# A change to a kernel

A Trainium2 kernel in raw Bass. Each change is traced through the code before it is run; then its result is given, and at the end why.

## The inputs

From the reference program:

~~~python
kernel_name = 'mk_recurrent_d2_jaxref_r8_695a0a'
~~~

The reference program's inputs, by name, type and shape:

~~~text
L0_attn_x: float32 [8, 512, 128]
L0_attn_Wq: float32 [128, 128]
L0_attn_Wk: float32 [128, 128]
L0_attn_Wv: float32 [128, 128]
L0_attn_Wo: float32 [128, 128]
L0_attn_bo: float32 [128]
L0_attn_gamma: float32 [128]
L0_attn_beta: float32 [128]
L0_ffn_router_w: float32 [8, 128]
L0_ffn_w1: float32 [8, 512, 128]
L0_ffn_b1: float32 [8, 512]
L0_ffn_w2: float32 [8, 128, 512]
L0_ffn_b2: float32 [8, 128]
L1_attn_Wqkv: float32 [384, 128]
L1_attn_bqkv: float32 [384]
L1_attn_Wd: float32 [128, 128]
L1_attn_bd: float32 [128]
L1_ffn_w_g: float32 [128, 8]
L1_ffn_c_fc: float32 [8, 128, 512]
L1_ffn_c_proj: float32 [8, 512, 128]
~~~

## The kernel

This version passes the check below. Parts that the changes do not touch are left out, as marked.

~~~python
from contextlib import ExitStack
from itertools import count
import concourse.bass as bass
import numpy as np
from concourse import mybir
P = 128
B, L, D = 8, 512, 128
T = B * L
NT = T // P
LT = L // P
E, H = 8, 512
HC = H // P
NH = 16
HD = D // NH
BH = B * NH
CAP = 1280
GROUP = 4
OWN = 8
PRODS = 4
RING = 32
# ... lines 21 to 25 left out
ROWS = len(K_PARTS) * HD
PAD = P // 2 - ROWS
EPS = 1e-5
BIG = -2.0 ** 100
F32 = mybir.dt.float32
# ... lines 31 to 39 stand in the diff
        self.eng, self.sem, self.n = eng, sem, 0
    def __call__(self, ins):
        self.n += 1
        ins.then_inc(self.sem, 1)
        self.eng.wait_ge(self.sem, self.n)
def tensors(nc, ctx):
    sems, stage = [], next(STAGES)
    def sb(name, shape, dt=F32):
        return ctx.enter_context(nc.sbuf_tensor(name, shape, dt))
    def sem(name):
        sems.append(nc.alloc_semaphore(f"{name}_{stage}"))
        return sems[-1]
    def clear():
        if sems:
            nc.clear_and_free_semaphores(sems)
# ... lines 55 to 61 stand in the diff
        stats = sb(name + "stats", [P, NT, 6])
        mv = sb(name + "mv", [P, NT, 2])
        rstd = sb(name + "rstd", [P, NT])
        x_in = [sem(f"{name}x_in{g}") for g in range(B)]
        dve_done, xn_ready = sem(name + "dve_done"), sem(name + "xn_ready")
# ... lines 67 to 72 stand in the diff
                for g in range(B):
                    sp.dma_start(x[:, g * G:(g + 1) * G, :],
                                 x_dram[g].rearrange("(t p) d -> p t d", p=P)).then_inc(x_in[g], 16)
            if loads:
                loads(sp)
        @block.vector
        def _(dve):
            link = Chain(dve, dve_done)
            def statistics(g):
                s = slice(g * G, (g + 1) * G)
                if x_dram is not None:
                    dve.wait_ge(x_in[g], 16)
# ... lines 85 to 90 left out
                nc.vector.tensor_scalar(rstd[:, s], mv[:, s, 1], EPS, None, ALU.add).then_inc(var_ready, 1)
            def scale(g):
                dve.wait_ge(std_ready, g + 1)
                s = slice(g * G, (g + 1) * G)
                link(nc.vector.reciprocal(rstd[:, s], rstd[:, s]))
                for t in range(g * G, (g + 1) * G):
                    last = nc.vector.tensor_scalar(xn[:, t, :], x[:, t, :], mv[:, t, 0:1], rstd[:, t:t + 1],
                                                   ALU.subtract, ALU.mult)
                last.then_inc(xn_ready, 1)
# ... lines 100 to 105 left out
        def _(pe):
# ... lines 107 to 110 left out
            for g in range(B):
# ... lines 112 to 116 left out
                last.then_inc(turned, 1)
# ... lines 118 to 121 left out
        def _(act):
            def root(g):
                act.wait_ge(var_ready, g + 1)
                nc.scalar.activation(rstd[:, g * G:(g + 1) * G], rstd[:, g * G:(g + 1) * G], ACT.Sqrt).then_inc(std_ready, 1)
            root(0)
            for g in range(B):
                if g + 1 < B:
# ... lines 129 to 135 stand in the diff
        eq, eqT = sb("eq", [P, LT, P]), sb("eqT", [P, L])
        v = sb("v", [P, LT, P])
        ctxT, cw = sb("ctxT", [P, P]), sb("cw", [P, P])
        neg_kmax, ksum, rk = sb("neg_kmax", [P, 1]), sb("ksum", [P, 2]), sb("rk", [P, 1])
# ... lines 140 to 142 left out
        k_exp, q_exp, v_copy = sem("k_exp"), sem("q_exp"), sem("v_copy")
        k_turned, q_turned, k_copied, q_copied = sem("k_turned"), sem("q_turned"), sem("k_copied"), sem("q_copied")
        ctx_mm, ctx_copied, cw_mm, cw_copied = sem("ctx_mm"), sem("ctx_copied"), sem("cw_mm"), sem("cw_copied")
        var_ready, std_ready = sem("yvar_ready"), sem("ystd_ready")
# ... lines 147 to 152 stand in the diff
                if b >= 1:
                    pe.wait_ge(k_exp, b)
                nc.tensor.matmul(ps_k[:, :], wk[:, :], xnT[:, b * L:(b + 1) * L], start=True, stop=True).then_inc(k_mm, 1)
                if b >= 1:
# ... lines 157 to 163 left out
            pe.wait_ge(w_in, 16 * 7)
# ... lines 165 to 206 left out
        def _(act):
            for b in range(B):
# ... lines 209 to 227 left out
                for t in range(LT):
                    last = nc.scalar.activation(eq[:, t, :], ps_qv[t // 2][:, (t % 2) * 256:(t % 2) * 256 + P], ACT.Exp,
                                                bias=neg_qmax[:, t:t + 1], accum_out=qsum[:, b % 2, t:t + 1])
# ... lines 231 to 238 left out
        def _(dve):
            link = Chain(dve, dve_done)
# ... lines 241 to 262 left out
            for b in range(B):
# ... lines 264 to 274 left out
                nc.vector.tensor_scalar(cw[:, :], ps_c[:, P:2 * P], rk[:, 0:1], float(D) ** -0.5, ALU.mult,
                                        ALU.mult).then_inc(cw_copied, 1)
# ... lines 277 to 286 left out
                link(nc.vector.tensor_tensor(y, y, row(0), ALU.add))
                for t in range(LT):
                    last = nc.vector.bn_stats(stats[:, t, :], y[:, t, :])
                link(last)
                for t in range(LT):
                    last = nc.vector.bn_aggr(mv[:, b * LT + t, :], stats[:, t, :])
                link(last)
# ... lines 294 to 311 stand in the diff
        logit = sb(name + "logit", [P, NT, E])
        top = sb(name + "top", [P, NT, 8])
        idx = sb(name + "idx", [P, NT, 8], U32)
        idxf = sb(name + "idxf", [P, 2, NT])
        oh = sb(name + "oh", [P, 2, E, NT])
        wt = sb(name + "wt", [P, 2, NT])
        gap = sb(name + "gap", [P, NT])
        cw2 = sb(name + "cw2", [P, E, NT])
        cwT = sb(name + "cwT", [P, 2, P])
        totals = sb(name + "totals", [P, 2, E, NT])
        before = sb(name + "before", [P, 2, E, NT])
        oh_ready = sem(name + "oh_ready")
        gap_ready, gap_exp, dve_done = sem(name + "gap_ready"), sem(name + "gap_exp"), sem(name + "dve_done")
        ranks_mm, cw_ready, cw_turned = sem(name + "ranks_mm"), sem(name + "cw_ready"), sem(name + "cw_turned")
        cw_copied, cw_out = sem(name + "cw_copied"), sem(name + "cw_out")
        block = ctx.enter_context(nc.Block())
        iota8, ones, upper, ident = const["iota8"], const["ones"], const["upper"], const["ident"]
        @block.sync
        def _(sp):
            if loads:
                loads(sp)
            if cwT_dram is not None:
                sp.wait_ge(cw_copied, 1)
                for h in range(2):
                    sp.dma_start(cwT_dram.rearrange("(h e) (t p) -> h (e t) p", h=2, p=P)[h],
                                 cwT[:, h, :]).then_inc(cw_out, 16)
                sp.wait_ge(cw_out, 32)
        @block.tensor
        def _(pe):
            if capacity:
                pe.wait_ge(oh_ready, 1)
                ohf = oh[:, :, :, :].rearrange("p k e t -> p (k e t)")
# ... lines 344 to 352 left out
        def _(act):
            act.wait_ge(gap_ready, 1)
            nc.scalar.activation(gap[:, :], gap[:, :], ACT.Exp).then_inc(gap_exp, 1)
        @block.vector
        def _(dve):
            link = Chain(dve, dve_done)
# ... lines 359 to 370 left out
            last.then_inc(oh_ready, 1)
            dve.wait_ge(oh_ready, 1)
            dve.wait_ge(gap_exp, 1)
# ... lines 374 to 376 left out
            if capacity:
                flat = "p k e t -> p (k e t)"
                dve.wait_ge(ranks_mm, 1)
# ... lines 380 to 387 left out
                link(nc.vector.tensor_tensor(before[:, :, :, :].rearrange(flat), before[:, :, :, :].rearrange(flat), bank[1][:, :], ALU.add))
                link(nc.vector.scalar_tensor_tensor(out=oh[:, :, :, :].rearrange(flat), in0=before[:, :, :, :].rearrange(flat),
                                                    scalar=float(capacity), in1=oh[:, :, :, :].rearrange(flat),
                                                    op0=ALU.is_lt, op1=ALU.mult))
            link(nc.vector.tensor_tensor(cw2[:, :, :], oh[:, 0, :, :], wt[:, 0:1, :].broadcast_to([P, E, NT]), ALU.mult))
            link(nc.vector.tensor_tensor(cw[:, :, :], oh[:, 1, :, :], wt[:, 1:2, :].broadcast_to([P, E, NT]), ALU.mult))
            nc.vector.tensor_tensor(cw[:, :, :], cw[:, :, :], cw2[:, :, :], ALU.add).then_inc(cw_ready, 1)
# ... lines 395 to 518 stand in the diff
        self.nc, self.xnT, self.acc, self.cw, self.h = nc, xnT, acc, cw, hidden
        self.w1_dram, self.w2_dram = w1_dram, w2_dram
        self.up_banks, self.down_bank = up_banks, down_bank
        self.w1 = [sb(f"step_w1_{i}", [P, H]) for i in range(2)]
        self.w2 = [sb(f"step_w2_{i}", [P, HC, D]) for i in range(2)]
        self.term = sb("step_term", [P, 2, LT, D])
        self.w_in = [sem(f"step_w_in{i}") for i in range(2)]
        self.up_mm, self.gelu_done, self.down_mm = sem("step_up_mm"), sem("step_gelu"), sem("step_down_mm")
        self.term_done, self.acc_done = sem("step_term"), sem("step_acc")
    def load_expert(self, sp, e):
        if e >= 2:
            sp.wait_ge(self.down_mm, (e - 1) * self.NC)
        sp.dma_start(self.w1[e % 2][:, :], self.w1_dram[e]).then_inc(self.w_in[e % 2], 16)
        sp.dma_start(self.w2[e % 2][:, :, :], self.w2_dram[e].rearrange("(c p) d -> p c d", p=P)).then_inc(self.w_in[e % 2], 16)
    def up(self, pe, k):
        e, c = divmod(k, self.NC)
        pe.wait_ge(self.w_in[e % 2], 32 * (e // 2 + 1))
        for hc in range(HC):
            if k >= 1:
                pe.wait_ge(self.gelu_done, (k - 1) * HC + hc + 1)
            self.nc.tensor.matmul(self.up_banks[hc][:, :], self.w1[e % 2][:, hc * P:(hc + 1) * P],
                                  self.xnT[:, c * L:(c + 1) * L], start=True, stop=True).then_inc(self.up_mm, 1)
    def down(self, pe, k):
        e = k // self.NC
        pe.wait_ge(self.gelu_done, (k + 1) * HC)
        if k >= 1:
            pe.wait_ge(self.term_done, k)
# ... lines 546 to 550 left out
    def gelu(self, act, k):
        if k >= 2:
            act.wait_ge(self.down_mm, k - 1)
        for hc in range(HC):
            act.wait_ge(self.up_mm, k * HC + hc + 1)
            self.nc.scalar.activation(self.h[k % 2][:, hc, :], self.up_banks[hc][:, :], ACT.Gelu).then_inc(self.gelu_done, 1)
    def weigh(self, act, k):
# ... lines 558 to 566 left out
    def add(self, pool, k):
# ... lines 568 to 575 left out
def combine(nc, name, x, s, acc, out, out_dram, stored, wait, ident, bank):
    with ExitStack() as ctx:
        sb, sem = tensors(nc, ctx)
        g = sb(name + "g", [P, 2, LT, P])
        turned, silu_done, prod_done, done = sem(name + "turned"), sem(name + "silu"), sem(name + "prod"), sem(name + "done")
        block = ctx.enter_context(nc.Block())
        @block.tensor
        def _(pe):
            for b in range(B if ident is not None else 0):
                if b >= 2:
                    pe.wait_ge(silu_done, b - 1)
                for t in range(LT):
                    last = nc.tensor.transpose(bank[b % 2][:, t * P:(t + 1) * P],
                                               acc[:, (b * LT + t) * P:(b * LT + t + 1) * P], ident[:, :])
                last.then_inc(turned, 1)
# ... lines 591 to 602 left out
        def _(dve):
            for b in range(B):
                ts = slice(b * LT, (b + 1) * LT)
                dve.wait_ge(silu_done, b + 1)
                nc.vector.tensor_tensor(g[:, b % 2, :, :], g[:, b % 2, :, :], s[:, ts, :], ALU.mult).then_inc(prod_done, 1)
                dve.wait_ge(prod_done, b + 1)
                nc.vector.tensor_tensor(out[:, ts, :], g[:, b % 2, :, :], x[:, ts, :], ALU.add).then_inc(done, 1)
        @block.sync
        def _(sp):
            for b in range(B):
                sp.wait_ge(done, b + 1)
                sp.dma_start(out_dram[b].rearrange("(t p) d -> p t d", p=P),
                             out[:, b * LT:(b + 1) * LT, :]).then_inc(stored, 16)
            if wait:
                sp.wait_ge(stored, 16 * B)
def project_qkv(nc, xnT, wT, wsT, bias, rot, w_in, bank, k_stack, q_stack, vT_dram):
    with ExitStack() as ctx:
        sb, sem = tensors(nc, ctx)
        part = sb("rot_part", [P, 2, L])
# ... lines 622 to 631 left out
        block = ctx.enter_context(nc.Block())
        @block.gpsimd
        def _(pool):
            nc.gpsimd.memset(pad[:, :], 1.0).then_inc(ones_set, 1)
# ... lines 636 to 715 left out
    bank, big, ident = w["bank"], w["big"], w["ident"]
    with ExitStack() as ctx:
        sb, sem = tensors(nc, ctx)
# ... lines 719 to 732 left out
        prod = sb("prod", [P, PRODS, P])
# ... lines 734 to 740 left out
        steps = ExpertSteps(nc, sb, sem, xnT, acc, w["L1_ffn_c_fc"], w["L1_ffn_c_proj"], w["cw"], hidden,
                            bank[3:7], bank[7])
        with nc.Block() as block:
            @block.sync
            def _(sp):
                sp.dma_start(Rb[:, 0:2, :], w["masks"]).then_inc(c_in, 16)
                for i in range(2):
                    steps.load_expert(sp, i)
            @block.vector
            def _(dve):
                nc.vector.tensor_copy(identb[:, :], ident[:, :])
                nc.vector.memset(Qmax[1][:, :, :], 0.0)
                dve.wait_ge(c_in, 16)
                nc.vector.tensor_copy(masks[:, :, :], Rb[:, 0:2, :])
            @block.gpsimd
            def _(pool):
                nc.gpsimd.memset(Qmax[0][:, :, :], 0.0)
        for I in range(-1, LT):
# ... lines 759 to 765 left out
            def _(pe):
                turn_rows(nc, A, LT - 1, ident, bank[0:2], rows_turned)
            @block.scalar
            def _(act):
                keep_rows(nc, act, Apos, LT - 1, bank[0:2], rows_turned, rows_kept)
# ... lines 771 to 773 left out
    scale = float(HD) ** -0.5
# ... lines 775 to 778 left out
        sb, sem = tensors(nc, ctx)
# ... lines 780 to 787 left out
        block = ctx.enter_context(nc.Block())
# ... lines 789 to 794 left out
            def _(pool):
                for i in range(2):
                    nc.gpsimd.memset(Qexp[i][:, :, :], 0.0)
                nc.gpsimd.memset(Apos[:, :], 1.0)
                nc.gpsimd.memset(one[:, :], 0.0).then_inc(one_cleared, 1)
                pool.wait_ge(one_cleared, 1)
                nc.gpsimd.memset(one[:, HD:HD + 1], 1.0)
# ... lines 802 to 964 left out
        last = nc.tensor.transpose(banks[d // 4][:, (d % 4) * P:(d % 4 + 1) * P], A[:, d, I * P:(I + 1) * P], ident[:, :])
# ... lines 966 to 968 left out
    rows = Apos[:, I * BH * (HD + 1):(I + 1) * BH * (HD + 1)].rearrange("p (b d) -> p d b", d=HD + 1)
# ... lines 970 to 974 left out
def solve_block(nc, I, Ed, Rb, rZ, Pn, prod, A, ident, bank, steps):
# ... lines 976 to 980 left out
    with ExitStack() as ctx:
        sb, sem = tensors(nc, ctx)
# ... lines 983 to 985 left out
        block = ctx.enter_context(nc.Block())
        t0 = I * P
        @block.sync
        def _(sp):
            if I:
                for i in range(2):
                    steps.load_expert(sp, 2 * I + i)
        @block.tensor
        def _(pe):
            def turn(g):
                if g >= 2:
                    pe.wait_ge(probs_in, (g - 1) * GROUP)
                keys = -(-(g + 1) * GROUP // 32) * 32
                for i in range(GROUP):
                    last = nc.tensor.transpose(bank[g % 2][:, i * P:i * P + keys], Ed[0:keys, :, g * GROUP + i],
                                               ident[0:keys, 0:keys])
                last.then_inc(probs_turned, 1)
# ... lines 1003 to 1010 left out
        def _(act):
            def copy(g):
                act.wait_ge(probs_turned, g + 1)
                if (g + 1) * GROUP > RING:
                    act.wait_ge(row_done, HD * ((g + 1) * GROUP - RING - 1))
                for i in range(GROUP):
                    r = g * GROUP + i
                    nc.scalar.activation(Pn[:, r % RING, 0:r + 1], bank[g % 2][:, i * P:i * P + r + 1], ACT.Copy,
                                         scale=rZ[:, r:r + 1]).then_inc(probs_in, 1)
# ... lines 1020 to 1028 left out
        def _(pool):
            def own_terms(g):
                ts = slice(t0 + g * OWN, t0 + (g + 1) * OWN)
                first = g * OWN % RING
# ... lines 1033 to 1066 left out
def project_out(nc, x, x_dram, s, w, Apos):
    bank, ident = w["bank"], w["ident"]
    with ExitStack() as ctx:
        sb, sem = tensors(nc, ctx)
        wdT, bd, aT = sb("wdT", [P, D]), sb("bd", [P, D]), sb("aT", [P, T])
        rows = sb("rows_b", [P, 2, LT, P])
        x_in, w_in, picked = sem("x_in"), sem("wd_in"), sem("picked")
        turned, copied, mm, read = sem("a_turned"), sem("a_copied"), sem("wd_mm"), sem("wd_read")
        block = ctx.enter_context(nc.Block())
        @block.sync
        def _(sp):
            sp.dma_start(wdT[:, :], w["wdT"]).then_inc(w_in, 16)
            sp.dma_start(bd[:, :], w["bd"].rearrange("(a d) -> a d", a=1).broadcast_to([P, D])).then_inc(w_in, 16)
            sp.dma_start(x[:, :, :].rearrange("p (b t) d -> p b t d", b=B),
                         x_dram.rearrange("b (t p) d -> p b t d", p=P)).then_inc(x_in, 16)
            sp.wait_ge(x_in, 16)
# ... lines 1083 to 1093 left out
        def _(pe):
# ... lines 1095 to 1102 left out
            pe.wait_ge(w_in, 32)
            for b in range(B):
# ... lines 1105 to 1109 left out
                last.then_inc(turned, 1)
# ... lines 1111 to 1114 left out
        def _(act):
            for b in range(B):
                act.wait_ge(turned, b + 1)
                nc.scalar.copy(aT[:, b * L:(b + 1) * L], bank[2 + b % 2][:, :]).then_inc(copied, 1)
        @block.vector
        def _(dve):
            dve.wait_ge(w_in, 32)
            for b in range(B):
                dve.wait_ge(mm, b + 1)
                nc.vector.tensor_tensor(s[:, b * LT:(b + 1) * LT, :], bank[b % 2][:, :].rearrange("p (t d) -> p t d", t=LT),
                                        bd[:, :].rearrange("p (a d) -> p a d", a=1).broadcast_to([P, LT, D]),
                                        ALU.add).then_inc(read, 1)
def program(nc, w, cst, out):
    with ExitStack() as ctx:
# ... lines 1129 to 1136 stand in the diff
            @block.sync
            def _(sp):
                for n, t in const.items():
                    sp.dma_start(t[:, :], cst[n]).then_inc(c_in, 16)
                for t, n in zip(wg, ("L0_rwT", "L1_ffn_w_g")):
                    sp.dma_start(t[:, :], w[n]).then_inc(c_in, 16)
                sp.wait_ge(c_in, 16 * (len(const) + 2))
        ident = const["ident"]
        xnT, cw = sb("xnT", [P, T]), sb("gate_cw", [P, E, NT])
        x_dram = nc.dram_tensor("x_dram", (B, L, D), F32).ap()
        vT_dram = nc.dram_tensor("vT_dram", (P, T), F32).ap()
        k_stack = nc.dram_tensor("k_stack", (B, 2, ROWS + PAD, NSLOT, L), BF16).ap()
        q_stack = nc.dram_tensor("q_stack", (B, 2, ROWS, NSLOT, L), BF16).ap()
        max_dram = nc.dram_tensor("max_dram", (B, 2, NSLOT, 3, P), BF16).ap()
        sum_dram = nc.dram_tensor("sum_dram", (B, LT, P, P), F32).ap()
        more = {**w, **cst, "bank": bank, "big": big, "ident": ident, "cw": cw}
# ... lines 1153 to 1163 stand in the diff
                        sp.dma_start(dst, w["L0_attn_" + n]).then_inc(w_in, 16)
# ... lines 1165 to 1176 stand in the diff
        acc = ctx.enter_context(nc.sbuf_tensor("acc1", [P, NT, D], F32))
        Apos = ctx.enter_context(nc.sbuf_tensor("Apos", [P, (LT * BH) * (HD + 1) + 32], F32))
        with ExitStack() as layer:
            sb, _ = tensors(nc, layer)
            A = sb("A", [P, HD, L])
            with ExitStack() as part:
                sb, sem = tensors(nc, part)
                wT, wsT = sb("wqkvT", [P, 3 * D]), sb("wswapT", [P, 2 * D])
                bias = sb("qkv_bias", [P, 5])
                rot = sb("rot", [P, 2, L])
                w_in = sem("qkv_w_in")
                def qkv_weights(sp):
                    for dst, n in ((wT[:, :], "wqkvT"), (wsT[:, :], "wswapT"), (bias[:, :], "qkv_bias"), (rot[:, :, :], "rot")):
                        sp.dma_start(dst, more[n]).then_inc(w_in, 16)
# ... lines 1191 to 1193 left out
        with ExitStack() as layer:
            sb, sem = tensors(nc, layer)
# ... lines 1196 to 1199 left out
def _layouts(a):
# ... lines 1201 to 1211 left out
    wq, wk, wv = a["L1_attn_Wqkv"].reshape(3, D, D)
# ... lines 1213 to 1219 left out
def _constants():
# ... lines 1221 to 1224 left out
    rot[:, 0, :, 1], rot[:, 1, :, 1] = -np.sin(t), np.sin(t)
    later = np.where(i[None, :] > i[:, None], BIG, 0.0)
    return {
        "rot": rot.reshape(P, 2, L),
        "masks": np.stack([later, later.T], axis=1).astype(np.float32),
        "ident": np.eye(P, dtype=np.float32),
# ... lines 1231 to 1236 stand in the diff
    from concourse import mybir as _mybir
    from concourse.bass_utils import run_bass_kernel_spmd as _run
    nc = _bacc.Bacc("TRN2", target_bir_lowering=False, num_devices=1)
    arrays = {}
# ... lines 1241 to 1248 left out
    cst = dram(_constants())
# ... lines 1250 to 1253 left out
~~~

## The check

Each version is built for the chip and then run in the instruction-level simulator with its race detector on. The run must end, and the outputs must be finite and agree with the reference within bounds. A version can fail by a data race, a semaphore race, a deadlock, NaN or inf, wrong values, a read of memory that it has not written, or a refusal by the build. The simulator fills memory that was never written with NaN and refuses most reads of bytes that still belong to an earlier tile.

## Change 1, to the kernel above

~~~diff
--- before.py
+++ after.py
@@ -31,9 +31,14 @@
 BF16 = mybir.dt.bfloat16
 F32R = mybir.dt.float32r
 U32 = mybir.dt.uint32
+I32 = mybir.dt.int32
 ALU = mybir.AluOpType
 ACT = mybir.ActivationFunctionType
 AX_X = mybir.AxisListType.X
+TS = 256
+NTL = (2 * T + E * (TS - 1)) // TS
+ROW = 132
+STEPS = T // TS
 STAGES = count()
 class Chain:
     def __init__(self, eng, sem):
@@ -55,7 +60,7 @@
             nc.all_engine_barrier()
     ctx.callback(clear)
     return sb, sem
-def normalise(nc, name, x_dram, x, xn, xnT, wg, ident, bank, loads=None):
+def normalise(nc, name, x_dram, x, xn, xnT, wg, ident, bank, loads=None, prepare=None):
     G = LT
     with ExitStack() as ctx:
         sb, sem = tensors(nc, ctx)
@@ -67,6 +72,10 @@
         turned, copied = sem(name + "turned"), sem(name + "copied")
         var_ready, std_ready = sem(name + "var_ready"), sem(name + "std_ready")
         block = ctx.enter_context(nc.Block())
+        if prepare:
+            @block.gpsimd
+            def _(pool):
+                prepare(pool)
         @block.sync
         def _(sp):
             if x_dram is not None:
@@ -129,7 +138,7 @@
                     root(g + 1)
                 act.wait_ge(turned, g + 1)
                 nc.scalar.copy(xnT[:, g * L:(g + 1) * L], bank[g % 2][:, :]).then_inc(copied, 1)
-def linear_attention(nc, xn, xnT, s, rows, mv, rstd, wk, wqv, wo, w_in, ident, bank):
+def linear_attention(nc, xn, xnT, s, rows, mv, rstd, wk, wqv, wo, w_in, ident, bank, send):
     with ExitStack() as ctx:
         sb, sem = tensors(nc, ctx)
         ek, ekT = sb("ek", [P, L]), sb("ekT", [P, LT, P])
@@ -147,6 +156,9 @@
         out_mm, out_read, dve_done = sem("out_mm"), sem("out_read"), sem("attn_dve_done")
         block = ctx.enter_context(nc.Block())
         ps_k, ps_qv, ps_kT, ps_qT, ps_c, ps_o = bank[0], (bank[1], bank[2]), bank[3], bank[4], bank[5], bank[6]
+        @block.gpsimd
+        def _(pool):
+            send(pool)
         @block.tensor
         def _(pe):
             def project(b):
@@ -294,18 +306,103 @@
             nc.vector.tensor_scalar(rstd[:, :], mv[:, :, 1], EPS, None, ALU.add).then_inc(var_ready, 1)
             dve.wait_ge(std_ready, 1)
             link(nc.vector.reciprocal(rstd[:, :], rstd[:, :]))
-def finish_layernorm(nc, pool, done, part, b, s, rows, mv, rstd):
-    if part == 0:
-        if b:
-            pool.wait_ge(done, b)
-        for t in range(b * LT, (b + 1) * LT):
-            last = nc.gpsimd.tensor_scalar(s[:, t, :], s[:, t, :], mv[:, t, 0:1], rstd[:, t:t + 1], ALU.subtract, ALU.mult)
-        last.then_inc(done, 1)
-    else:
-        y = s[:, b * LT:(b + 1) * LT, :]
-        for n, op in ((0, ALU.mult), (1, ALU.add)):
-            pool.wait_ge(done, B + 2 * b + n)
-            nc.gpsimd.tensor_tensor(y, y, rows[:, n + 1:n + 2, :].broadcast_to([P, LT, D]), op).then_inc(done, 1)
+def route(nc, name, rows, slot, wt, eid, const, bank):
+    with ExitStack() as ctx:
+        sb, sem = tensors(nc, ctx)
+        logit = sb(name + "logit", [P, NT, E])
+        top = sb(name + "top", [P, NT, 8])
+        idx = sb(name + "idx", [P, NT, 8], U32)
+        idxf = sb(name + "idxf", [P, 2, NT])
+        oh = sb(name + "oh", [P, 2, E, NT])
+        gap = sb(name + "gap", [P, NT])
+        totals = sb(name + "totals", [P, 2, E, NT])
+        place = sb(name + "place", [P, 2, E, NT])
+        more = sb(name + "more", [P, E, STEPS])
+        tiles, last_tile, first = sb(name + "tiles", [P, E]), sb(name + "last_tile", [P, E]), sb(name + "first", [P, E])
+        past = sb(name + "past", [P, NTL, E])
+        slotf, eidf = sb(name + "slotf", [P, 2, NT]), sb(name + "eidf", [P, NTL])
+        oh_ready, ranks_mm = sem(name + "oh_ready"), sem(name + "ranks_mm")
+        gap_ready, gap_exp, dve_done = sem(name + "gap_ready"), sem(name + "gap_exp"), sem(name + "dve_done")
+        block = ctx.enter_context(nc.Block())
+        iota8, ones, upper = const["iota8"], const["ones"], const["upper"]
+        steps, tile_no = const["steps"], const["tile_no"]
+        @block.gpsimd
+        def _(pool):
+            for k in range(2):
+                nc.gpsimd.memset(rows[k][:, :, D + 1:ROW], 0.0)
+                nc.gpsimd.iota(rows[k][:, :, D:D + 1].bitcast(I32).rearrange("p t a -> p (t a)"), [[P, NT]], base=k * T,
+                               channel_multiplier=1)
+        @block.tensor
+        def _(pe):
+            pe.wait_ge(oh_ready, 1)
+            ohf = oh[:, :, :, :].rearrange("p k e t -> p (k e t)")
+            nc.tensor.matmul(bank[1][:, :], upper[:, :], ohf, start=True, stop=True)
+            nc.tensor.matmul(bank[2][:, :], ones[:, :], ohf, start=True, stop=True).then_inc(ranks_mm, 1)
+        @block.scalar
+        def _(act):
+            act.wait_ge(gap_ready, 1)
+            nc.scalar.activation(gap[:, :], gap[:, :], ACT.Exp).then_inc(gap_exp, 1)
+            for h in range(2):
+                ts = slice(h * NT // 2, (h + 1) * NT // 2)
+                nc.scalar.copy(rows[1][:, ts, 0:D], rows[0][:, ts, 0:D])
+        @block.vector
+        def _(dve):
+            link = Chain(dve, dve_done)
+            link(nc.vector.tensor_copy(logit[:, :, :].rearrange("p t e -> p (t e)"), bank[7][:, 0:NT * E]))
+            for t in range(NT):
+                last = nc.vector.max(top[:, t, :], logit[:, t, :])
+            link(last)
+            for t in range(NT):
+                last = nc.vector.max_index(idx[:, t, :], top[:, t, :], logit[:, t, :])
+            link(last)
+            nc.vector.tensor_tensor(gap[:, :], top[:, :, 1], top[:, :, 0], ALU.subtract).then_inc(gap_ready, 1)
+            link(nc.vector.tensor_copy(idxf[:, :, :], idx[:, :, 0:2].rearrange("p t k -> p k t")))
+            for k in range(2):
+                last = nc.vector.tensor_tensor(oh[:, k, :, :], iota8[:, :].rearrange("p (e a) -> p e a", a=1).broadcast_to([P, E, NT]),
+                                               idxf[:, k:k + 1, :].broadcast_to([P, E, NT]), ALU.is_equal)
+            last.then_inc(oh_ready, 1)
+            dve.wait_ge(oh_ready, 1)
+            dve.wait_ge(gap_exp, 1)
+            link(nc.vector.tensor_scalar(wt[:, 1, :], gap[:, :], 1.0, None, ALU.add))
+            link(nc.vector.reciprocal(wt[:, 0, :], wt[:, 1, :]))
+            link(nc.vector.tensor_tensor(wt[:, 1, :], gap[:, :], wt[:, 0, :], ALU.mult))
+            flat = "p k e t -> p (k e t)"
+            dve.wait_ge(ranks_mm, 1)
+            link(nc.vector.tensor_copy(totals[:, :, :, :].rearrange(flat), bank[2][:, :]))
+            for k in range(2):
+                for e in range(E):
+                    last = nc.vector.tensor_tensor_scan(place[:, k, e, :], ones[:, 0:NT], totals[:, k, e, :],
+                                                        0.0 if k == 0 else place[:, 0, e, NT - 1:NT],
+                                                        ALU.mult, ALU.add)
+                link(last)
+            link(nc.vector.tensor_tensor(more[:, :, :], steps[:, :].rearrange("p (a j) -> p a j", a=1).broadcast_to([P, E, STEPS]),
+                                         place[:, 1, :, NT - 1:NT].broadcast_to([P, E, STEPS]), ALU.is_lt))
+            link(nc.vector.tensor_reduce(tiles[:, :], more[:, :, :], AX_X, ALU.add))
+            link(nc.vector.tensor_tensor_scan(last_tile[:, :], ones[:, 0:E], tiles[:, :], 0.0, ALU.mult, ALU.add))
+            link(nc.vector.tensor_tensor(first[:, :], last_tile[:, :], tiles[:, :], ALU.subtract))
+            link(nc.vector.tensor_scalar(first[:, :], first[:, :], float(TS), None, ALU.mult))
+            link(nc.vector.tensor_tensor(past[:, :, :], tile_no[:, :].rearrange("p (j a) -> p j a", a=1).broadcast_to([P, NTL, E]),
+                                         last_tile[:, :].rearrange("p (a e) -> p a e", a=1).broadcast_to([P, NTL, E]), ALU.is_ge))
+            link(nc.vector.tensor_reduce(eidf[:, :], past[:, :, :], AX_X, ALU.add))
+            link(nc.vector.tensor_scalar(eid[:, :], eidf[:, :], float(E - 1), None, ALU.min))
+            link(nc.vector.tensor_tensor(place[:, :, :, :], place[:, :, :, :], totals[:, :, :, :], ALU.subtract))
+            link(nc.vector.tensor_tensor(place[:, :, :, :].rearrange(flat), place[:, :, :, :].rearrange(flat), bank[1][:, :], ALU.add))
+            for k in range(2):
+                last = nc.vector.tensor_tensor(place[:, k, :, :], place[:, k, :, :],
+                                               first[:, :].rearrange("p (e a) -> p e a", a=1).broadcast_to([P, E, NT]), ALU.add)
+            link(last)
+            link(nc.vector.tensor_tensor(place[:, :, :, :].rearrange(flat), place[:, :, :, :].rearrange(flat), oh[:, :, :, :].rearrange(flat), ALU.mult))
+            for k in range(2):
+                last = nc.vector.tensor_reduce(slotf[:, k, :], place[:, k, :, :].rearrange("p e t -> p t e"), AX_X, ALU.add)
+            link(last)
+            link(nc.vector.tensor_copy(slot[:, :, :], slotf[:, :, :]))
+def send_rows(nc, pool, rows, slot, rows_dram, rows_set, sent):
+    pool.wait_ge(rows_set, 16)
+    for k in range(2):
+        for t in range(NT):
+            nc.gpsimd.indirect_dma_start(rows_dram, bass.IndirectOffsetOnAxis(slot[:, k, t:t + 1], 0),
+                                         rows[k][:, t, :], None).then_inc(sent, 16)
+    pool.wait_ge(sent, 16 * 2 * NT)
 def gate(nc, name, capacity, cw, cwT_dram, const, bank, loads=None):
     with ExitStack() as ctx:
         sb, sem = tensors(nc, ctx)
@@ -395,124 +492,184 @@
             if cwT_dram is not None:
                 dve.wait_ge(cw_turned, 1)
                 nc.vector.tensor_copy(cwT[:, :, :].rearrange("p h q -> p (h q)"), bank[3][:, 0:2 * P]).then_inc(cw_copied, 1)
-def experts(nc, name, xnT, acc, w1_dram, w2_dram, b1_dram, b2_dram, cwT_dram, bank, finish):
-    NC = T // L
-    K = E * NC
+def routed_experts(nc, name, eid, rows_dram, o_dram, w1_dram, w2_dram, b1_dram, b2_dram, ident, bank, big, finish):
+    NB, NO = 3, 4
+    s, lrows, mv, rstd = finish
     with ExitStack() as ctx:
         sb, sem = tensors(nc, ctx)
-        w1 = [sb(f"{name}w1_{i}", [P, H]) for i in range(2)]
-        w2 = [sb(f"{name}w2_{i}", [P, HC, D]) for i in range(2)]
-        b1 = [sb(f"{name}b1_{i}", [P, HC]) for i in range(2)]
-        cwb = [sb(f"{name}cwb_{i}", [P, T]) for i in range(2)]
-        b2, cwT = sb(name + "b2", [E, D]), sb(name + "cwT", [E, T])
-        h = [sb(f"{name}h{i}", [P, HC, L]) for i in range(2)]
-        term = sb(name + "term", [P, 2, L])
-        w_in, aux_in = [sem(f"{name}w_in{i}") for i in range(2)], [sem(f"{name}aux_in{i}") for i in range(2)]
-        b2_in, up_mm, gelu_done = sem(name + "b2_in"), sem(name + "up_mm"), sem(name + "gelu_done")
-        down_mm, term_done, acc_done = sem(name + "down_mm"), sem(name + "term_done"), sem(name + "acc_done")
-        bias_mm, acc_set, finished = sem(name + "bias_mm"), sem(name + "acc_set"), sem(name + "finished")
+        w1 = [sb(f"{name}w1_{i}", [P, H]) for i in range(NB)]
+        w2 = [sb(f"{name}w2_{i}", [P, HC, D]) for i in range(NB)]
+        b1 = [sb(f"{name}b1_{i}", [P, HC]) for i in range(NB)]
+        b2 = [sb(f"{name}b2_{i}", [P, D]) for i in range(NB)]
+        xt = [sb(f"{name}xt_{i}", [P, 2, ROW]) for i in range(NB)]
+        xT = [sb(f"{name}xT_{i}", [P, TS]) for i in range(2)]
+        h = [sb(f"{name}h_{i}", [P, HC, TS]) for i in range(2)]
+        o = [sb(f"{name}o_{i}", [P, 2, D]) for i in range(NO)]
+        to = [sb(f"{name}to_{i}", [P, 2], U32) for i in range(NO)]
+        x_in = [sem(f"{name}x_in{i}") for i in range(NB)]
+        w_in = [sem(f"{name}w_in{i}") for i in range(NB)]
+        turned, xT_done, to_done = sem(name + "turned"), sem(name + "xT_done"), sem(name + "to_done")
+        up_mm, gelu_done, down_mm, o_done = sem(name + "up_mm"), sem(name + "gelu"), sem(name + "down_mm"), sem(name + "o_done")
+        o_out = [sem(f"{name}o_out{i}") for i in range(NO)]
+        finished = sem(name + "finished")
         block = ctx.enter_context(nc.Block())
         @block.sync
         def _(sp):
-            def load_w(e):
-                i = e % 2
-                if e >= 2:
-                    sp.wait_ge(down_mm, (e - 1) * NC)
-                sp.dma_start(w1[i][:, :], w1_dram[e]).then_inc(w_in[i], 16)
-                sp.dma_start(w2[i][:, :, :], w2_dram[e].rearrange("(c p) d -> p c d", p=P)).then_inc(w_in[i], 16)
-            def load_aux(e):
-                i = e % 2
-                if e >= 2:
-                    sp.wait_ge(term_done, (e - 1) * NC)
-                sp.dma_start(b1[i][:, :], b1_dram[e]).then_inc(aux_in[i], 16)
-                sp.dma_start(cwb[i][:, :], cwT_dram[e:e + 1, :].broadcast_to([P, T])).then_inc(aux_in[i], 16)
-            load_w(0)
-            sp.dma_start(b2[:, :], b2_dram).then_inc(b2_in, 16)
-            sp.dma_start(cwT[:, :], cwT_dram).then_inc(b2_in, 16)
-            load_aux(0)
-            load_w(1)
-            load_aux(1)
-            for e in range(2, E):
-                load_w(e)
-                load_aux(e)
+            for i in range(NTL):
+                n = i % NB
+                if i >= NB:
+                    sp.wait_ge(to_done, i - NB + 1)
+                    sp.wait_ge(turned, i - NB + 1)
+                sp.dma_start(xt[n][:, :, :], rows_dram[i * TS:(i + 1) * TS].rearrange("(j p) c -> p j c", p=P)).then_inc(x_in[n], 16)
+                e = sp.value_load(eid[0:1, i:i + 1], min_val=0, max_val=E - 1)
+                if i >= NB:
+                    sp.wait_ge(o_done, i - NB + 1)
+                sp.dma_start(w1[n][:, :], w1_dram[bass.ds(e, 1)].rearrange("a d h -> (a d) h")).then_inc(w_in[n], 16)
+                sp.dma_start(b1[n][:, :], b1_dram[bass.ds(e, 1)].rearrange("a p c -> (a p) c")).then_inc(w_in[n], 16)
+                sp.dma_start(w2[n][:, :, :], w2_dram[bass.ds(e, 1)].rearrange("a (c p) d -> p (a c) d", p=P)).then_inc(w_in[n], 16)
+                sp.dma_start(b2[n][:, :], b2_dram[bass.ds(e, 1), :].broadcast_to([P, D])).then_inc(w_in[n], 16)
         @block.tensor
         def _(pe):
-            def bias(c):
-                if c >= 2:
-                    pe.wait_ge(acc_set, c - 1)
-                nc.tensor.matmul(bank[6 + c % 2][:, :], b2[:, :], cwT[:, c * L:(c + 1) * L],
-                                 start=True, stop=True).then_inc(bias_mm, 1)
-            def up(k):
-                e, c = divmod(k, NC)
-                if c == 0:
-                    pe.wait_ge(w_in[e % 2], 32 * (e // 2 + 1))
+            def turn(i):
+                pe.wait_ge(x_in[i % NB], 16 * (i // NB + 1))
+                if i >= 2:
+                    pe.wait_ge(xT_done, i - 1)
+                for j in range(2):
+                    last = nc.tensor.transpose(bank[i % 2][:, j * P:(j + 1) * P], xt[i % NB][:, j, 0:D], ident[:, :])
+                last.then_inc(turned, 1)
+            def up(i):
+                pe.wait_ge(w_in[i % NB], 64 * (i // NB + 1))
+                pe.wait_ge(xT_done, i + 1)
+                if i >= 2:
+                    pe.wait_ge(gelu_done, HC * (i - 1))
                 for hc in range(HC):
-                    if k:
-                        pe.wait_ge(gelu_done, (k - 1) * HC + hc + 1)
-                    nc.tensor.matmul(bank[hc][:, :], w1[e % 2][:, hc * P:(hc + 1) * P], xnT[:, c * L:(c + 1) * L],
+                    nc.tensor.matmul(big[1 + i % 2][:, hc * TS:(hc + 1) * TS], w1[i % NB][:, hc * P:(hc + 1) * P], xT[i % 2][:, :],
                                      start=True, stop=True).then_inc(up_mm, 1)
-            def down(k):
-                e = k // NC
-                pe.wait_ge(gelu_done, (k + 1) * HC)
-                if k >= 2:
-                    pe.wait_ge(term_done, k - 1)
-                for hc in range(HC):
-                    last = nc.tensor.matmul(bank[4 + k % 2][:, :], w2[e % 2][:, hc, :], h[k % 2][:, hc, :],
-                                            start=(hc == 0), stop=(hc == HC - 1))
+            def down(i):
+                pe.wait_ge(gelu_done, HC * (i + 1))
+                if i >= 2:
+                    pe.wait_ge(o_done, i - 1)
+                for j in range(2):
+                    for hc in range(HC):
+                        last = nc.tensor.matmul(bank[6 + i % 2][:, j * D:(j + 1) * D], h[i % 2][:, hc, j * P:(j + 1) * P],
+                                                w2[i % NB][:, hc, :], start=(hc == 0), stop=(hc == HC - 1))
                 last.then_inc(down_mm, 1)
-            pe.wait_ge(b2_in, 32)
-            for k in range(K):
-                up(k)
-                if k < NC:
-                    bias(k)
-                if k:
-                    down(k - 1)
-            down(K - 1)
+            turn(0)
+            for i in range(NTL):
+                up(i)
+                if i + 1 < NTL:
+                    turn(i + 1)
+                if i:
+                    down(i - 1)
+            down(NTL - 1)
         @block.scalar
         def _(act):
-            for k in range(K):
-                e, c = divmod(k, NC)
-                if c == 0:
-                    act.wait_ge(aux_in[e % 2], 32 * (e // 2 + 1))
-                if k >= 2:
-                    act.wait_ge(down_mm, k - 1)
+            for i in range(NTL):
+                act.wait_ge(w_in[i % NB], 64 * (i // NB + 1))
+                if i >= 2:
+                    act.wait_ge(down_mm, i - 1)
                 for hc in range(HC):
-                    act.wait_ge(up_mm, k * HC + hc + 1)
-                    nc.scalar.activation(h[k % 2][:, hc, :], bank[hc][:, :], ACT.Gelu,
-                                         bias=b1[e % 2][:, hc:hc + 1]).then_inc(gelu_done, 1)
+                    act.wait_ge(up_mm, HC * i + hc + 1)
+                    nc.scalar.activation(h[i % 2][:, hc, :], big[1 + i % 2][:, hc * TS:(hc + 1) * TS], ACT.Gelu,
+                                         bias=b1[i % NB][:, hc:hc + 1]).then_inc(gelu_done, 1)
         @block.gpsimd
         def _(pool):
-            for k in range(K):
-                e, c = divmod(k, NC)
-                if k < NC:
-                    pool.wait_ge(acc_set, k + 1)
-                pool.wait_ge(term_done, k + 1)
-                if k:
-                    pool.wait_ge(acc_done, k)
-                out = acc[:, c * L:(c + 1) * L]
-                nc.gpsimd.tensor_tensor(out, out, term[:, k % 2, :], ALU.add).then_inc(acc_done, 1)
-                if e < 2:
-                    finish_layernorm(nc, pool, finished, e, c, *finish)
+            for i in range(NTL):
+                pool.wait_ge(o_done, i + 1)
+                pool.wait_ge(to_done, i + 1)
+                for j in range(2):
+                    nc.gpsimd.indirect_dma_start(o_dram, bass.IndirectOffsetOnAxis(to[i % NO][:, j:j + 1], 0),
+                                                 o[i % NO][:, j, :], None).then_inc(o_out[i % NO], 16)
+            for n in range(NO):
+                pool.wait_ge(o_out[n], 32 * len(range(n, NTL, NO)))
         @block.vector
         def _(dve):
-            def keep_bias(c):
-                dve.wait_ge(bias_mm, c + 1)
-                nc.vector.tensor_copy(acc[:, c * L:(c + 1) * L], bank[6 + c % 2][:, :]).then_inc(acc_set, 1)
-            def weigh(k):
-                e, c = divmod(k, NC)
-                if c == 0:
-                    dve.wait_ge(aux_in[e % 2], 32 * (e // 2 + 1))
-                if k >= 2:
-                    dve.wait_ge(acc_done, k - 1)
-                dve.wait_ge(down_mm, k + 1)
-                nc.vector.tensor_tensor(term[:, k % 2, :], bank[4 + k % 2][:, :], cwb[e % 2][:, c * L:(c + 1) * L],
-                                        ALU.mult).then_inc(term_done, 1)
-            keep_bias(0)
-            keep_bias(1)
-            for k in range(K):
-                if k + 2 < NC:
-                    keep_bias(k + 2)
-                weigh(k)
+            link = Chain(dve, finished)
+            def take(i):
+                dve.wait_ge(turned, i + 1)
+                if i >= 2:
+                    dve.wait_ge(up_mm, HC * (i - 1))
+                nc.vector.tensor_copy(xT[i % 2][:, :], bank[i % 2][:, 0:TS]).then_inc(xT_done, 1)
+                if i >= NO:
+                    dve.wait_ge(o_out[i % NO], 32 * (i // NO))
+                nc.vector.tensor_copy(to[i % NO][:, :], xt[i % NB][:, :, D:D + 1].bitcast(U32).rearrange("p j a -> p (j a)")).then_inc(to_done, 1)
+            def give(i):
+                dve.wait_ge(w_in[i % NB], 64 * (i // NB + 1))
+                dve.wait_ge(down_mm, i + 1)
+                nc.vector.tensor_tensor(o[i % NO][:, :, :], bank[6 + i % 2][:, 0:2 * D].rearrange("p (j d) -> p j d", j=2),
+                                        b2[i % NB][:, :].rearrange("p (a d) -> p a d", a=1).broadcast_to([P, 2, D]),
+                                        ALU.add).then_inc(o_done, 1)
+            def finish_batch(b):
+                for t in range(b * LT, (b + 1) * LT):
+                    last = nc.vector.tensor_scalar(s[:, t, :], s[:, t, :], mv[:, t, 0:1], rstd[:, t:t + 1], ALU.subtract, ALU.mult)
+                link(last)
+                y = s[:, b * LT:(b + 1) * LT, :]
+                for n, op in ((1, ALU.mult), (2, ALU.add)):
+                    link(nc.vector.tensor_tensor(y, y, lrows[:, n:n + 1, :].broadcast_to([P, LT, D]), op))
+            take(0)
+            for i in range(NTL):
+                if i + 1 < NTL:
+                    take(i + 1)
+                if i:
+                    give(i - 1)
+                if 2 <= i < 2 + B:
+                    finish_batch(i - 2)
+            give(NTL - 1)
+def combine_rows(nc, name, x, s, wt, o_dram, out_dram, stored, wait):
+    with ExitStack() as ctx:
+        sb, sem = tensors(nc, ctx)
+        r = [sb(f"{name}r{k}", [P, NT, D]) for k in range(2)]
+        g = sb(name + "g", [P, 2, LT, D])
+        r_in = [sem(f"{name}r_in{b}") for b in range(B)]
+        scaled, summed, silu_done, prod_done, done = (sem(name + "scaled"), sem(name + "summed"), sem(name + "silu"),
+                                                      sem(name + "prod"), sem(name + "done"))
+        block = ctx.enter_context(nc.Block())
+        @block.sync
+        def _(sp):
+            for b in range(B):
+                for k in range(2):
+                    sp.dma_start(r[k][:, b * LT:(b + 1) * LT, :],
+                                 o_dram[k * T + b * L:k * T + (b + 1) * L].rearrange("(t p) d -> p t d", p=P)).then_inc(r_in[b], 16)
+            for b in range(B):
+                sp.wait_ge(done, b + 1)
+                sp.dma_start(out_dram[b].rearrange("(t p) d -> p t d", p=P),
+                             x[:, b * LT:(b + 1) * LT, :]).then_inc(stored, 16)
+            if wait:
+                sp.wait_ge(stored, 16 * B)
+        @block.vector
+        def _(dve):
+            def mix(b):
+                dve.wait_ge(scaled, b + 1)
+                for t in range(b * LT, (b + 1) * LT):
+                    last = nc.vector.scalar_tensor_tensor(out=r[1][:, t, :], in0=r[1][:, t, :], scalar=wt[:, 1, t:t + 1], in1=r[0][:, t, :],
+                                                          op0=ALU.mult, op1=ALU.add)
+                last.then_inc(summed, 1)
+            def close(b):
+                ts = slice(b * LT, (b + 1) * LT)
+                dve.wait_ge(silu_done, b + 1)
+                nc.vector.tensor_tensor(g[:, b % 2, :, :], g[:, b % 2, :, :], s[:, ts, :], ALU.mult).then_inc(prod_done, 1)
+                dve.wait_ge(prod_done, b + 1)
+                nc.vector.tensor_tensor(x[:, ts, :], g[:, b % 2, :, :], x[:, ts, :], ALU.add).then_inc(done, 1)
+            mix(0)
+            for b in range(B):
+                if b + 1 < B:
+                    mix(b + 1)
+                close(b)
+        @block.scalar
+        def _(act):
+            def scale(b):
+                act.wait_ge(r_in[b], 32)
+                for t in range(b * LT, (b + 1) * LT):
+                    last = nc.scalar.activation(r[0][:, t, :], r[0][:, t, :], ACT.Copy, scale=wt[:, 0, t:t + 1])
+                last.then_inc(scaled, 1)
+            scale(0)
+            for b in range(B):
+                if b + 1 < B:
+                    scale(b + 1)
+                act.wait_ge(summed, b + 1)
+                if b >= 2:
+                    act.wait_ge(done, b - 1)
+                nc.scalar.activation(g[:, b % 2, :, :], r[1][:, b * LT:(b + 1) * LT, :], ACT.Silu).then_inc(silu_done, 1)
 class ExpertSteps:
     NC = T // L
     def __init__(self, nc, sb, sem, xnT, acc, w1_dram, w2_dram, cw, hidden, up_banks, down_bank):
@@ -1129,8 +1286,9 @@
         sb, sem = tensors(nc, ctx)
         big = [ctx.enter_context(nc.psum_tensor(f"banks{i}", [P, 1024], F32)) for i in range(4)]
         bank = [big[i // 2][:, (i % 2) * 512:(i % 2 + 1) * 512] for i in range(8)]
-        cwT_dram = nc.dram_tensor("cwT_dram", (E, T), F32).ap()
-        const = {n: sb(n + "_c", list(cst[n].shape)) for n in ("ident", "upper", "ones", "iota8")}
+        rows_dram = nc.dram_tensor("rows_dram", (NTL * TS, ROW), F32).ap()
+        o_dram = nc.dram_tensor("o_dram", (2 * T + P, D), F32).ap()
+        const = {n: sb(n + "_c", list(cst[n].shape)) for n in ("ident", "upper", "ones", "iota8", "steps", "tile_no")}
         wg = [sb(f"wg{i}", [P, E]) for i in range(2)]
         c_in = sem("const_in")
         with nc.Block() as block:
@@ -1153,11 +1311,15 @@
         with ExitStack() as layer:
             sb, sem = tensors(nc, layer)
             x_stored = sem("x_stored")
-            x, s, acc = sb("x", [P, NT, D]), sb("s", [P, NT, D]), sb("acc", [P, T])
+            x, s = sb("x", [P, NT, D]), sb("s", [P, NT, D])
+            slot, wt, eid = sb("slot", [P, 2, NT], U32), sb("wt", [P, 2, NT]), sb("eid", [P, NTL], U32)
+            blank = sb("blank", [P, ROW])
+            rows_set, blank_set, sent = sem("rows_set"), sem("blank_set"), sem("sent")
             rows, mv, rstd = sb("rows", [P, 3, D]), sb("ymv", [P, NT, 2]), sb("yrstd", [P, NT])
             with ExitStack() as part:
                 sb, sem = tensors(nc, part)
-                xn = sb("xn", [P, NT, D])
+                xr = [sb(f"xr{k}", [P, NT, ROW]) for k in range(2)]
+                xn = xr[0][:, :, 0:D]
                 wk, wqv, wo, w_in = sb("wk", [P, D]), sb("wqv", [P, 2, D]), sb("wo", [P, D]), sem("attn_w_in")
                 def attention_weights(sp):
                     for dst, n in ((wk[:, :], "Wk"), (wqv[:, 0, :], "Wq"), (wqv[:, 1, :], "Wv"), (wo[:, :], "Wo")):
@@ -1165,12 +1327,20 @@
                     for i, n in enumerate(("bo", "gamma", "beta")):
                         sp.dma_start(rows[:, i, :],
                                      w["L0_attn_" + n].rearrange("(a d) -> a d", a=1).broadcast_to([P, D])).then_inc(w_in, 16)
-                normalise(nc, "n0_", w["L0_attn_x"], x, xn, xnT, wg[0], ident, bank, attention_weights)
-                linear_attention(nc, xn, xnT, s, rows, mv, rstd, wk, wqv, wo, w_in, ident, bank)
-            gate(nc, "g0_", None, cw, cwT_dram, const, bank)
-            experts(nc, "e0_", xnT, acc, w["L0_w1T"], w["L0_w2T"], w["L0_b1T"], w["L0_ffn_b2"], cwT_dram, bank,
-                    (s, rows, mv, rstd))
-            combine(nc, "c0_", x, s, acc, x, x_dram, x_stored, False, ident, bank)
+                    sp.wait_ge(blank_set, 2)
+                    sp.dma_start(rows_dram.rearrange("(n p) c -> p n c", p=P),
+                                 blank[:, :].rearrange("p (a c) -> p a c", a=1).broadcast_to([P, NTL * TS // P, ROW])).then_inc(rows_set, 16)
+                def blank_rows(pool):
+                    nc.gpsimd.memset(blank[:, :], 0.0).then_inc(blank_set, 1)
+                    pool.wait_ge(blank_set, 1)
+                    nc.gpsimd.iota(blank[:, D:D + 1].bitcast(I32), [[0, 1]], base=2 * T, channel_multiplier=1).then_inc(blank_set, 1)
+                normalise(nc, "n0_", w["L0_attn_x"], x, xn, xnT, wg[0], ident, bank, attention_weights, blank_rows)
+                route(nc, "g0_", xr, slot, wt, eid, const, bank)
+                linear_attention(nc, xn, xnT, s, rows, mv, rstd, wk, wqv, wo, w_in, ident, bank,
+                                 lambda pool: send_rows(nc, pool, xr, slot, rows_dram, rows_set, sent))
+            routed_experts(nc, "e0_", eid, rows_dram, o_dram, w["L0_w1T"], w["L0_w2T"], w["L0_b1T"], w["L0_ffn_b2"],
+                           ident, bank, big, (s, rows, mv, rstd))
+            combine_rows(nc, "c0_", x, s, wt, o_dram, x_dram, x_stored, False)
             sb, _ = tensors(nc, layer)
             normalise(nc, "n1_", None, x, sb("xn1", [P, NT, D]), xnT, wg[1], ident, bank,
                       lambda sp: sp.wait_ge(x_stored, 16 * B))
@@ -1231,6 +1401,8 @@
         "upper": (i[:, None] < i[None, :]).astype(np.float32),
         "ones": np.ones((P, P), np.float32),
         "iota8": np.tile(np.arange(8, dtype=np.float32), (P, 1)),
+        "steps": np.tile(np.arange(STEPS, dtype=np.float32) * TS, (P, 1)),
+        "tile_no": np.tile(np.arange(NTL, dtype=np.float32), (P, 1)),
     }
 def kernel(**inputs):
     import concourse.bacc as _bacc
~~~

### Trace

1. Hunks in order.
- Constants: I32, TS=256, NTL=(8192+8·255)//256=39, ROW=132, STEPS=16.
- `normalise`: optional gpsimd `prepare`.
- `linear_attention`: gpsimd block running `send`.
- `finish_layernorm` goes; `route` (banks 1, 2, 7; `slot`, `wt`, `eid`) and `send_rows` arrive.
- `experts` becomes `routed_experts` (banks 0–1, `big[1..2]` = banks 2–5, banks 6–7; rings NB=3, NO=4) with `combine_rows`.
- `program`: `rows_dram` (9984×132), `o_dram` (8320×128), `slot`, `wt`, `eid`, `blank`, `xr`; new call order.
- `_constants`: `steps`, `tile_no`.

2. Blank rows. Pool does `memset(blank)`, inc to 1, `wait_ge(blank_set, 1)`, then an iota of 8192+p into column D, inc to 2. SP waits for 2 and writes all 9984 rows; row n·128+p gets id 8192+p. `send_rows` begins with `pool.wait_ge(rows_set, 16)`. Every row of `rows_dram` has data before a scatter or a read, and ids reach 8319, inside the 8320 rows of `o_dram`.

3. Is 39 tiles enough, and STEPS=16? An expert gets at most 4096 rows, because the top two differ per token: 16 tiles. The sum of ceilings is at most floor(10232/256)=39. `eid` is clamped to 7, so tiles past the end still load a legal expert.

4. `route` arithmetic. `place` is scanned inclusively over t for k=0, then continued for k=1 from `place[:, 0, e, NT - 1:NT]` after a `link`. Subtracting `totals` makes it exclusive; bank 1 adds the count of earlier partitions (upper is i<j); `first` adds the expert's tile base; multiplying by `oh` and summing over e gives a unique slot. Bank 7 holds the logits from `normalise` (its writer is in left-out lines), and `route` now runs directly after it. The matmuls are 2·8·32=512 columns, one bank each, and DVE waits for `ranks_mm` from the second. Each DVE instruction has one PSUM input. Values are sound.

5. Payload columns. Pool writes columns 128..131 of both `xr`; ACT fills `rows[1][:, ts, 0:D]` from `rows[0]`; DVE filled `rows[0]` through `xn`. The columns are disjoint, and the scatter runs in the next block. `sent` is awaited at 16·64=1024 before `xr` is freed. How left-out lines of `linear_attention` use `xn`, now a strided view, is not visible.

6. `routed_experts` input rings. SP at i=3: waits `to_done`≥1 and `turned`≥1, then refills `xt[0]`; waits `o_done`≥1, then refills the weights. `o_done` for tile 0 follows `down_mm`, which follows its gelus, so w1, b1, w2 and b2 of slot 0 are free. At i=20, n=2: `o_done`≥18 means tile 17 is given. At i=38, n=2: ≥36, tile 35. `w_in` rises 64 per use and its next use starts only after all waiters passed. No mixed increments.

7. Deadlock? PE order is up(i), turn(i+1), down(i-1); DVE order is take(i+1), give(i-1). For i=3: take(4) needs `turned`≥5 and `o_out[0]`≥32, which follows give(0), issued at i=1. turn(4) needs x of tile 4, which SP issues after tile 3's weights, needing `o_done`≥1. That is also behind. The chain advances; up(38), down(38) and give(38) end it.

8. PSUM of `turn` and `take`. turn(i) writes bank i%2 after `xT_done`≥i-1, when take(i-2) has read it. Within one tile DVE waits for `turned`, put on the second transpose. take(i) and turn(i+1) sit in different banks. That pair is kept apart.

9. PSUM of `up` and gelu. PE writes `big[1 + i % 2][:, hc * TS:(hc + 1) * TS]` for hc 0..3, each `.then_inc(up_mm, 1)`. `big` entries are 1024 fp32, two banks. For i=0: hc=0 is bank 2 columns 0–255, hc=1 is bank 2 columns 256–511, hc=2 and 3 are bank 3. What orders ACT's read of hc=0 against PE's write of hc=1? ACT waits `act.wait_ge(self.up_mm…)` in the older class; here it is `act.wait_ge(up_mm, HC * i + hc + 1)`, which is 1 for i=0, hc=0. So ACT may start on bank 2 once the first matmul completes. PE's only waits in `up` stand before the hc loop (`w_in`, `xT_done`, and `gelu_done` for tile i-2); between hc=0 and hc=1 there is none. PE then writes bank 2, all 128 partitions, while ACT reads bank 2, all 128 partitions.

10. Does disjointness of columns rescue it? The Trainium skill's PSUM page says no: two different engines on one bank and quadrant at once collide even on disjoint columns, and must be guarded by bank. The two matmuls are issued back to back, so the second is in flight as the first one's increment wakes ACT. The same holds for hc=2 against hc=3 in bank 3, and at i=19 (banks 4, 5) and i=38 (banks 2, 3). The removed `experts` gave each hc its own bank, `bank[hc][:, :]`, so this sharing is new.

11. `down` and `give`. Four accumulations per j into bank 6+i%2, j=0 group closed before j=1 starts at other columns, so the cleared bits do no harm. `down_mm` comes from the last matmul, and give waits for it; down(i) waits `o_done`≥i-1. One engine at a time on each bank.

12. Scatter to `o_dram`. Real rows are unique. Blank ids repeat: 9984-8192=1792 blank rows share 128 ids. In any entirely blank tile j=0 and j=1 both write rows 8192–8319, and neighbouring tiles' blanks can meet as well; the only wait on `o_out` before those at the end of Pool's block comes four tiles later. The DMA page of the Trainium skill says one queue does not order two DMAs. These are unordered writes to the same DRAM bytes, though never read later. Whether they are counted depends on how the detector resolves indirect targets.

13. `combine_rows`. r_in[b]≥32 covers both k loads; ACT scales r0, DVE mixes after `scaled`, Silu after `summed`, g reused after `done`≥b-1. All 8192 rows read were written, and pool waited on every `o_out`. Correct values.

14. Weighing: routing arithmetic, rings and progress hold. Step 9 leaves ACT reading half a PSUM bank while PE writes the other half, from tile 0 and with nothing ordering them. It comes before the repeated blank-row writes of step 12, which belong to the same class. The forecast is a data race, as a PSUM bank conflict between the `up` matmuls and the gelu reads.

Verdict before the run: it fails with a data race (chance of passing: 17 in 100).

### Result

The version failed with a data race.

~~~text
PsumBankConflict: PSUM bank conflict (core 0): Activation READ(banks1) and the earlier PE WRITE(banks1) both use PSUM bank 2, partitions 0-31, and nothing orders them: the earlier instruction is PE instruction #246 and engine Activation is only synchronized with PE instructions through #245.
Prior Instruction I-2685 :  PE Matmult out=[dt.float32@banks1_set+256:[[1024, 128], [1, 256]]] in=[dt.float32@e0_xT_0_set:[[256, 128], [1, 256]], dt.float32@e0_w1_0_set+128:[[512, 128], [1, 128]]] start_tensor_calc=True stop_tensor_calc=True tile_size=(128, 128) tile_position=(0, 0)  update:S[e0_up_mm_6]++1
Current Instruction I-3496 : ACT Activation wait:S[e0_up_mm_6]>=1 out=[dt.float32@e0_h_0_set:[[1024, 128], [1, 256]]] in=[dt.float32@banks1_set:[[1024, 128], [1, 256]], dt.float32@e0_b1_0_set:[[4, 128], [1, 1]], 1, 0] func=ActivationFunctionType.Gelu  update:S[e0_gelu_6]++1
~~~

## Trying a fix

Step 9 found this: I-2685 writes `banks1` at +256 while I-3496, released by `e0_up_mm_6`>=1, reads columns 0-255 of PSUM bank 2. The gelu wait must count both matmuls of its bank. Counting by pairs keeps the 256-column packing and lets the other bank proceed.

~~~diff
--- before.py
+++ after.py
@@ -570,5 +570,5 @@
                     act.wait_ge(down_mm, i - 1)
                 for hc in range(HC):
-                    act.wait_ge(up_mm, HC * i + hc + 1)
+                    act.wait_ge(up_mm, HC * i + 2 * (hc // 2) + 2)
                     nc.scalar.activation(h[i % 2][:, hc, :], big[1 + i % 2][:, hc * TS:(hc + 1) * TS], ACT.Gelu,
                                          bias=b1[i % NB][:, hc:hc + 1]).then_inc(gelu_done, 1)
~~~

The waits become 4i+2, 4i+2, 4i+4, 4i+4, so each bank is fully written before its first gelu. PE waits on no gelu inside the hc loop, and reuse of the pair already waits for all four gelus of tile i-2. Progress is kept. The remaining risk is the repeated blank ids scattered into `o_dram` without a wait, which the detector may now reach; the patch otherwise looks sufficient. Chance of passing: 74 in 100.

The patched version failed with a data race.

~~~text
RaceCondition: Single-core race (core 0)
WRITE(o_dram) without proper synchronization with prior op WRITE(o_dram) that updates e0_o_out0_6 to 144, but this WRITE only waited on e0_o_out0_6 >= 128 since its last clear or decrement (16 increments before that are not counted). Both are SDMA packets (numbered per (queue, engine) ring, over the whole run, in the order their producers registered them): prior is packet #96 on SWDGE queue 0 (qPoolDynamic) engine 0; current is packet #97 on SWDGE queue 0 (qPoolDynamic) engine 0: same ring (engine 0), but no packet from #96 up to (not including) #97 carries DMB or WB, and a bit on the later pa [cut]
[cut]
~~~

### A second try, on top of the first

The first patch held: the PSUM message is gone, and a fault it hid shows, the one weighed in step 12. The prior `WRITE(o_dram)` brings `e0_o_out0_6` to 144; the current one waited only for 128. Four uses of slot 0 give 4·32 = 128, so 144 is reached by one scatter of tile 16. Packets #96 and #97 share a ring, which does not order write after write; the message is cut there. An expert's partly filled tile has blank rows in both halves, and the iota with `[[0, 1]]` gives row n·128+p the id 8192+p for every n, so j=0 and j=1 repeat ids. Unique ids remove every such overlap, also between tiles, whereas waits after each scatter would serialise them. The repair needs 78 ids per partition and 9984 spare rows.

~~~diff
--- before.py
+++ after.py
@@ -398,5 +398,5 @@
             link(nc.vector.tensor_copy(slot[:, :, :], slotf[:, :, :]))
 def send_rows(nc, pool, rows, slot, rows_dram, rows_set, sent):
-    pool.wait_ge(rows_set, 16)
+    pool.wait_ge(rows_set, 32)
     for k in range(2):
         for t in range(NT):
@@ -1288,5 +1288,5 @@
         bank = [big[i // 2][:, (i % 2) * 512:(i % 2 + 1) * 512] for i in range(8)]
         rows_dram = nc.dram_tensor("rows_dram", (NTL * TS, ROW), F32).ap()
-        o_dram = nc.dram_tensor("o_dram", (2 * T + P, D), F32).ap()
+        o_dram = nc.dram_tensor("o_dram", (2 * T + NTL * TS, D), F32).ap()
         const = {n: sb(n + "_c", list(cst[n].shape)) for n in ("ident", "upper", "ones", "iota8", "steps", "tile_no")}
         wg = [sb(f"wg{i}", [P, E]) for i in range(2)]
@@ -1314,5 +1314,5 @@
             x, s = sb("x", [P, NT, D]), sb("s", [P, NT, D])
             slot, wt, eid = sb("slot", [P, 2, NT], U32), sb("wt", [P, 2, NT]), sb("eid", [P, NTL], U32)
-            blank = sb("blank", [P, ROW])
+            blank, tail = sb("blank", [P, ROW]), sb("blank_tail", [P, NTL * TS // P, ROW - D])
             rows_set, blank_set, sent = sem("rows_set"), sem("blank_set"), sem("sent")
             rows, mv, rstd = sb("rows", [P, 3, D]), sb("ymv", [P, NT, 2]), sb("yrstd", [P, NT])
@@ -1328,11 +1328,15 @@
                         sp.dma_start(rows[:, i, :],
                                      w["L0_attn_" + n].rearrange("(a d) -> a d", a=1).broadcast_to([P, D])).then_inc(w_in, 16)
-                    sp.wait_ge(blank_set, 2)
+                    sp.wait_ge(blank_set, 3)
                     sp.dma_start(rows_dram.rearrange("(n p) c -> p n c", p=P),
                                  blank[:, :].rearrange("p (a c) -> p a c", a=1).broadcast_to([P, NTL * TS // P, ROW])).then_inc(rows_set, 16)
+                    sp.wait_ge(rows_set, 16)
+                    sp.dma_start(rows_dram[:, D:ROW].rearrange("(n p) c -> p n c", p=P), tail[:, :, :]).then_inc(rows_set, 16)
                 def blank_rows(pool):
                     nc.gpsimd.memset(blank[:, :], 0.0).then_inc(blank_set, 1)
-                    pool.wait_ge(blank_set, 1)
-                    nc.gpsimd.iota(blank[:, D:D + 1].bitcast(I32), [[0, 1]], base=2 * T, channel_multiplier=1).then_inc(blank_set, 1)
+                    nc.gpsimd.memset(tail[:, :, :], 0.0).then_inc(blank_set, 1)
+                    pool.wait_ge(blank_set, 2)
+                    nc.gpsimd.iota(tail[:, :, 0:1].bitcast(I32).rearrange("p t a -> p (t a)"), [[P, NTL * TS // P]], base=2 * T,
+                                   channel_multiplier=1).then_inc(blank_set, 1)
                 normalise(nc, "n0_", w["L0_attn_x"], x, xn, xnT, wg[0], ident, bank, attention_weights, blank_rows)
                 route(nc, "g0_", xr, slot, wt, eid, const, bank)
~~~

Blank row n·128+p now carries id 8192+128n+p, up to 18175, inside 18176 rows of `o_dram`, so no two scatters name one row. The four tail columns are rewritten only after the blank write lands, and `send_rows` waits for both at 32. The new tile takes 78·4·4 = 1248 bytes per partition, which likely fits. Risks are a build objection to the 16-byte runs and a further fault in later blocks. Chance of passing: 84 in 100.

The patched version passed the check.

The run confirms that both reports are gone and the outputs agree; the patched version was not run on a chip. It cures both faults. It gives up the gelu's start after a bank's first matmul, and adds a tile, a DMA and spare rows. SP's wait on `rows_set` could go if the first DMA wrote columns 0:D alone.

"has blank rows in both halves" is too broad: a tile with 128 or more real rows has none in j=0.

## Why change 1 failed

The first fault is decided by the PSUM page of the Trainium skill: two engines are kept apart by bank and quadrant, disjoint columns included. The replaced `experts` used `bank[hc][:, :]`, one bank per slice, so a wait of `hc + 1` sufficed there.

The second fault is decided by the order of DMA writes. Within one ring a write after an earlier write is not ordered, and nothing is ordered across engines, so two scatters to the same rows need a completion wait or an explicit Pool drain between them. That the rows are never read does not excuse it: the race is between the writes. The replaced `experts` kept its sums in `acc` on the chip and had no scatter. Ids that differ for every blank row leave no common bytes, so no wait is needed.

A chip would be harmed by the first fault if the accesses overlapped, by the same page: `PSUM_COLLISION` and mostly wrong data for the reader. The second fault would leave the outputs as they are, because `combine_rows` reads only the first 8192 rows of `o_dram`; the check counts the unordered writes all the same.

The trace in hindsight. The forecast was right. Step 9 decided it, with step 10 supplying the bank rule.

Step 12's doubt, blank rows sharing 128 ids, was a real second fault: the check reported it once the first was mended, and the patched version gives each blank row its own id. Step 12 names entirely blank tiles; a partly filled tile with fewer than 128 real rows repeats ids between its halves as well.

Steps 4 and 5 leaned on left-out lines, and both said so: step 4 for the writer of bank 7, step 5 for the use of `xn`.

To carry over. When a matmul's output shrinks so that two slices fit in one 2 KiB PSUM bank, check that every matmul into that bank and the reader's 32-partition quadrants is ordered against the read, not just the matmul of the slice it reads. When scatters run without waits between them, give padding rows distinct targets too, even where nobody reads them.
